# A change to a kernel

A Trainium2 kernel in raw Bass. Each change is traced through the code before it is run; then its result is given, and at the end why.

## The inputs

From the reference program:

~~~python
kernel_name = 'mk_decoder_preln_d2_seqx_r8_7fca3c'
~~~

The reference program's inputs, by name, type and shape:

~~~text
x: float32 [4, 256, 128]
ctx_1024: float32 [4, 256, 128]
mask_BxS2_ik0: int32 [4, 256]
L0_attn_wq: float32 [128, 128]
L0_attn_wk: float32 [128, 128]
L0_attn_wv: float32 [128, 128]
L0_xattn_Wq: float32 [128, 128]
L0_xattn_Wk: float32 [128, 128]
L0_xattn_Wv: float32 [128, 128]
L0_xattn_Wo: float32 [128, 128]
L0_xattn_W_bias: float32 [256, 256]
L0_ffn_w_gate: float32 [8, 128]
L0_ffn_w_in: float32 [8, 512, 128]
L0_ffn_w_out: float32 [8, 128, 512]
L1_attn_Wq: float32 [128, 128]
L1_attn_bq: float32 [128]
L1_attn_Wk: float32 [128, 128]
L1_attn_bk: float32 [128]
L1_attn_Wv: float32 [128, 128]
L1_attn_bv: float32 [128]
L1_attn_Wo: float32 [128, 128]
L1_attn_bo: float32 [128]
L1_xattn_WQ: float32 [128, 128]
L1_xattn_WK: float32 [128, 128]
L1_xattn_WV: float32 [128, 128]
L1_xattn_WO: float32 [128, 128]
L1_ffn_Wg: float32 [4, 128, 4]
L1_ffn_bg: float32 [4, 4]
L1_ffn_W1: float32 [4, 128, 512]
L1_ffn_b1: float32 [4, 512]
L1_ffn_W2: float32 [4, 512, 128]
L1_ffn_b2: float32 [4, 128]
~~~

## The kernel

This version passes the check below. Parts that the changes do not touch are left out, as marked.

~~~python
import concourse.bass as bass
from concourse import mybir
from contextlib import ExitStack
B, T, D = 4, 256, 128
H, DH = 16, 8
P = 128
NT = B * T // P
TPB = T // P
HALF = B * T // 2
HPG = 4
G = H // HPG
QUAD = P // HPG
MAXROW = 3 * DH
E0, F0 = 8, 512
E1, F1, R1 = 4, 512, 4
FC = F1 // P
# ... lines 17 to 20 left out
class OwnOrder:
    def __init__(self, engine, semaphore):
        self.engine, self.semaphore, self.base, self.n = engine, semaphore, 0, 0
    def mark(self, instruction):
        instruction.then_inc(self.semaphore, 1)
        self.n += 1
    def wait(self):
        self.engine.wait_ge(self.semaphore, self.base + self.n)
    def step(self, instruction):
        self.mark(instruction)
        self.wait()
    def loop(self, i, first, per):
        self.outer, self.per = self.base + self.n - first * per, per
        self.base, self.n = i * per + self.outer, 0
    def end(self, i):
        assert self.n == self.per, self.n
        self.base, self.n = self.outer + i * self.per, 0
def decoder_kernel(nc, w, out):
# ... lines 39 to 42 left out
    with ctx:
        def sb(name, shape, dt=f32):
            return ctx.enter_context(nc.sbuf_tensor(name, shape, dt))
# ... lines 46 to 48 left out
        ident = sb("ident", [P, P])
# ... lines 50 to 72 left out
        selr = sb("selr", [P, 2, G, 2, P], f32r)
# ... lines 74 to 83 left out
        w0 = sb_early("w0", [P, 5, D])
        ctxT = sb_early("ctxT", [P, B * T])
        wctx = sb_early("wctx", [P, 4, D])
        wx0 = sb_early("wx0", [P, 2, D])
        wbiasT = sb_early("wbiasT", [P, TPB, T])
        expbT = sb_early("expbT", [P, TPB, T])
        ek_ekv = sb_early("ek_ekv", [P, 2, TPB, B, D])
        v_tok = sb_early("v_tok", [P, NT, D])
        ctx_max = sb_early("ctx_max", [P, TPB, D])
        early.close()
        w1hi = sb("w1hi", [P, E1, F1], f32r)
# ... lines 95 to 101 stand in the diff
        vare = sb("vare", [P, NT])
        xn = sb("xn", [P, NT, D])
        xnT = sb("xnT", [P, B * T])
        big = sb("big", [P, 8192])
        bigr = sb("bigr", [P, 8192], f32r)
        ps = ctx.enter_context(nc.psum_tensor("ps", [P, 8, 512], f32))
        w1f = wo0[:, 0:E1, :, :].rearrange("p e c d -> p e (c d)")
        w2f = wi0[:, 0:E1, :, :]
        sel = big[:, 4096:6144].rearrange("p (a g i m) -> p a g i m", a=2, g=G, i=2)
        ek, ekv = ek_ekv[:, 0, :, :, :], ek_ekv[:, 1, :, :, :]
        rot1 = (big[:, 0:1024].rearrange("p (a n) -> p a n", a=2),
# ... lines 113 to 116 left out
        qk = sb("qk", [P, G, 2, T], f32r)
        km = bigr[:, 4096:8192].rearrange("p (h t) -> p h t", h=H)
        vaug = sb("vaug", [P, TPB, H, QUAD])
        nmax = sb("nmax", [P, TPB, G, P])
        prob = big[:, 0:4096].rearrange("p (s n) -> p s n", s=8)
        oT = big[:, 6144:7168].rearrange("p (g t) -> p g t", g=G)
# ... lines 123 to 152 left out
        selh = sb("selh", [P, NT * E0])
        lsel = sb("lsel", [P, NT * E0])
        half_sum = sb("half_sum", [P, NT])
        dif = sb("dif", [P, NT * E0])
        cw = sb("cw", [P, NT * E0])
# ... lines 158 to 160 left out
        gates = nc.dram_tensor("gates", (2, E1, HALF), f32, kind="Internal").ap()
        S = {}
        def s(name):
            if name not in S:
                S[name] = sem(name)
            return S[name]
# ... lines 167 to 172 left out
        def wait(engine, semaphore, value):
            if not isinstance(value, int) or value > 0:
# ... lines 175 to 204 left out
        def _(sp):
            def load(name, dst, src):
                sp.dma_start(dst, src).then_inc(s("ld_" + name), 16)
# ... lines 208 to 236 left out
            def padded_keys(L, between=lambda n: None):
                for n in range(B * G):
                    b, g = n // G, n % G
                    if n < 2:
                        continue
                    if b == 0:
                        sp.wait_ge(s(L + "_stkev"), g + 3)
                    else:
                        sp.wait_ge(s(L + "_kev"), 2 * (b - 1) + g // 2 + 1)
                        sp.wait_ge(s(L + "_s"), H * (b - 1) + HPG * g + HPG)
                    for j in range(HPG):
                        rows = slice(QUAD * j, QUAD * j + QUAD)
                        sp.dma_start(km[rows, HPG * g + j, :].bitcast(f32), qk[rows, g, 1, :].bitcast(f32)
                                     ).then_inc(s(L + "_km%d" % g), 16)
                    between(n)
            sp.wait_ge(s("const"), 6)
            padded_keys("at0", lambda n: expert_weights(n - G) if G <= n < G + E0 else None)
            sp.wait_ge(s("we_pe"), E0)
            load("w1", w1f, w["w1"])
            load("w1", w2f, w["w2"])
# ... lines 257 to 265 stand in the diff
            for hf in range(2):
                n = slice(4 * hf, 4 * hf + 4)
                sp.wait_ge(s("final"), hf + 1)
                sp.dma_start(rows[:, n, :], x[:, n, :]).then_inc(s("stored"), 16)
            sp.wait_ge(s("stored"), 32)
        @block.gpsimd
        def _(pool):
            own = OwnOrder(pool, s("pool_own"))
            pool.sem_inc(s("ff1_pad"), 2)
            pool.memset(halfs[:, :], -0.5).then_inc(s("const"), 1)
# ... lines 276 to 282 left out
            def rstds(L, hf):
                n = slice(*ln_tiles(L, hf))
                pool.wait_ge(s("ln_mv"), ln(L, NT) + n.stop)
                own.step(pool.tensor_scalar(vare[:, n], mv[:, n, 1], LN_EPS, None, ALU.add))
                pool.tensor_tensor(rstd[:, n], vare[:, n], halfs[:, n], ALU.pow).then_inc(s("ln_rstd"), 1)
            def head_values(L, vals, b, g):
                pool.wait_ge(s(L + "_pv"), G * b + g + 1)
# ... lines 290 to 296 left out
            for n, a in enumerate((1, 0)):
                pool.wait_ge(s("at0_rot"), 4 + 2 * (n + 1))
                pool.tensor_tensor(rot1[0][:, a, T:2 * T], rot1[0][:, a, T:2 * T], rot2[0][:, a, T:2 * T], ALU.add
                                   ).then_inc(s("at0_sum1"), 1)
            def second_keys(L, before):
                pool.wait_ge(*before)
                pool.wait_ge(s(L + "_stkev"), 4)
                for j in range(HPG):
                    rows = slice(QUAD * j, QUAD * j + QUAD)
                    pool.tensor_copy(km[rows, HPG + j, :], qk[rows, 1, 1, :].bitcast(f32)).then_inc(s("keys1"), 1)
# ... lines 307 to 313 left out
            for g in range(G):
                head_values("at0", v_tok, 0, g)
            pool.wait_ge(s("ld_rope"), 16)
            for n, a in enumerate((1, 0)):
                for part, rows in enumerate((rot1[1], rot2[1])):
                    pool.wait_ge(s("at0_raw"), 2 * n + part + 1)
                    halves = rows[:, a, :].rearrange("p (b t) -> p b t", b=2)
                    own.mark(pool.tensor_tensor(halves, halves, rope[:, part:part + 1, :].broadcast_to([P, 2, T]),
                                                ALU.mult))
                own.wait()
                pool.tensor_tensor(rot1[1][:, a, :], rot1[1][:, a, :], rot2[1][:, a, :], ALU.add).then_inc(s("at0_sum1"), 1)
            for n, a in enumerate((1, 0)):
                pool.wait_ge(s("at0_hi"), 4 + n + 1)
                pool.tensor_tensor(qlo[:, a, HALF:2 * HALF], rot1[1][:, a, :], qhi[:, a, HALF:2 * HALF].bitcast(f32),
# ... lines 328 to 333 left out
            for b in range(1, B):
                for g in range(G):
                    head_values("at0", v_tok, b, g)
                    if b == 1 and g >= G - TPB:
                        context_differences(g - (G - TPB))
# ... lines 339 to 343 left out
            pool.tensor_tensor(ekv, ek, ekv, ALU.mult).then_inc(s("ctx_ekv"), 1)
# ... lines 345 to 347 left out
            def ratios(hf):
                c = slice(hf * HALF, hf * HALF + HALF)
                pool.wait_ge(s("xa0_rec"), hf + 1)
                pool.wait_ge(s("xa0_dne"), 2 * hf + 2)
                pool.tensor_tensor(ratio[:, c], ratio[:, c], weights[:, c], ALU.mult).then_inc(s("xa0_rat"), 1)
# ... lines 353 to 367 left out
            for n in range(NT):
                pool.wait_ge(s("ff0_pa"), n + 1)
                pool.wait_ge(s("ff0_pd"), n + 1)
                pool.tensor_tensor(prod[:, n % 2, 0:4, :], prod[:, n % 2, 0:4, :], prod[:, n % 2, 4:8, :], ALU.add
# ... lines 372 to 378 left out
            pool.tensor_tensor(x[:, :, :], x[:, :, :], bo1[:, :].unsqueeze(1).broadcast_to([P, NT, D]), ALU.add
# ... lines 380 to 402 left out
            def round_(r):
                for u in range(2 * E1):
                    U, hf = 2 * E1 * r + u, u // E1
                    c = slice(hf * HALF, hf * HALF + HALF)
                    pool.wait_ge(s("ff1_cmb"), 2 + U + 1)
                    pool.wait_ge(s("ff1_pad"), 2 + U)
                    pool.tensor_tensor(cur[:, c], cur[:, c], yw[:, u % 2, :], ALU.add).then_inc(s("ff1_pad"), 1)
            with pool.Fori(0, R1) as r:
                round_(r)
        @block.scalar
        def _(act):
# ... lines 414 to 420 stand in the diff
            def evacuate_xnT(L, hf, bank=None):
                act.wait_ge(s("ln_xT"), ln(L, 2) + hf + 1)
                a, z = ln_tiles(L, hf)
                act.activation(xnT[:, a * P:z * P], ps[:, bank or 6 + hf, 0:(z - a) * P], ACT.Copy
                               ).then_inc(s("ln_xnT"), 1)
            def context(n, bank):
                b, jt = n // TPB, n % TPB
                act.wait_ge(s("ctx_pe"), n + 1)
                act.activation(ek_ekv[:, :, jt, b, :], ps[:, bank, 0:2 * D].rearrange("p (a d) -> p a d", a=2), ACT.Copy)
                act.activation(v1_tok[:, n, :], ps[:, bank, 2 * D:3 * D], ACT.Copy).then_inc(s("ctx_ev"), 1)
            def self_values(hf, bank):
                act.wait_ge(s("at0_v"), hf + 1)
                act.activation(v_tok[:, 4 * hf:4 * hf + 4, :], ps[:, bank, :].rearrange("p (n d) -> p n d", d=D),
                               ACT.Copy).then_inc(s("at0_vev"), 1)
            def raw_projection(n):
                k = (2, 3, 0, 1)[n]
                act.wait_ge(s("at0_qk"), 4 + n + 1)
                act.activation((rot1[1], rot2[1])[k % 2][:, k // 2, :], ps[:, LATE_BANKS[n], :], ACT.Copy
                               ).then_inc(s("at0_raw"), 1)
            def rotated(ready, a, cols, source):
                act.wait_ge(*ready)
                act.activation(qhi[:, a, cols], source, ACT.Copy).then_inc(s("at0_hi"), 1)
            def evacuate_first_stacks(L):
# ... lines 444 to 446 left out
                for j in (1, 3):
                    rows = slice(QUAD * j, QUAD * j + QUAD)
                    act.activation(km[rows, j, :], ps[rows, FIRST_KEYS, T:2 * T], ACT.Identity,
                                   bias=one_row[rows, :]).then_inc(s(L + "_stkev"), 1)
                for g in range(1, G):
# ... lines 452 to 454 left out
            def evacuate_queries(L, b, g):
                act.wait_ge(s(L + "_qst"), G * (b - 1) + g + 1)
# ... lines 457 to 478 left out
            def rotated_late():
                for n, a in enumerate((1, 0)):
                    rotated((s("at0_sum1"), 2 + n + 1), a, slice(HALF, 2 * HALF), rot1[1][:, a, :])
# ... lines 482 to 490 left out
            def evacuate_aft_sums(hf):
                c = slice(hf * HALF, hf * HALF + HALF)
                act.wait_ge(s("xa0_dn"), 2 * hf + 1)
                act.activation(weights[:, c], ps[:, 2 * hf, :], ACT.Copy).then_inc(s("xa0_dne"), 1)
                act.wait_ge(s("xa0_dn"), 2 * hf + 2)
                act.activation(ratio[:, c], ps[:, 2 * hf + 1, :], ACT.Copy, scale=0.5).then_inc(s("xa0_dne"), 1)
            def attention(L, causal, beside, early):
                def slot(k, b):
# ... lines 499 to 508 left out
                    if head := lagging(k, b, 7):
                        bb, h = head
                        act.wait_ge(s(L + "_s"), H * bb + h + 1)
                        if h % HPG == 0:
                            act.wait_ge(s(L + "_pv"), G + G * bb + h // HPG - 1)
# ... lines 514 to 516 left out
                    if k in (1, 9) and b >= 1:
                        gg = k // 8
                        act.wait_ge(s(L + "_pv"), G + G * (b - 1) + 2 * gg + 2)
                        act.activation(oT[:, 2 * gg:2 * gg + 2, :], ps[:, 4, :].rearrange("p (g t) -> p g t", g=2),
                                       ACT.Copy).then_inc(s(L + "_oT"), 1)
                    if causal and k == 14 and b >= 1:
                        act.wait_ge(s(L + "_onT"), b)
                        act.activation(oNT[:, :, :], ps[:, 7, 0:TPB * P].rearrange("p (t n) -> p t n", t=TPB),
                                       ACT.Copy).then_inc(s(L + "_onTev"), 1)
# ... lines 526 to 531 left out
            for hf in range(2):
                evacuate_xnT("xa0", hf)
                act.wait_ge(s("xa0_q"), hf + 1)
                act.activation(gate_q[:, hf * HALF:hf * HALF + HALF], ps[:, 4 + hf, :], ACT.Tanh, scale=0.5
                               ).then_inc(s("xa0_th"), 1)
            for k in range(2):
                act.wait_ge(s("we_pe"), 4 * (k + 1))
                act.activation(we0[:, 4 * k:4 * k + 4, :], ps[:, 4 + k, :].rearrange("p (e d) -> p e d", d=D),
                               ACT.Copy).then_inc(s("we_ev"), 1)
            for hf in range(2):
                evacuate_xnT("ff0", hf)
            for hf in range(2):
                act.wait_ge(s("ctx_k1"), hf + 1)
                act.activation(k1hi[:, hf * HALF:hf * HALF + HALF], ps[:, 6 + hf, :], ACT.Copy).then_inc(s("ctx_hi"), 1)
            act.wait_ge(s("ctx_vm"), 1)
            act.activation(vmean[:, :, :], ps[:, 5, :].rearrange("p (b d) -> p b d", b=B), ACT.Copy
                           ).then_inc(s("ctx_vme"), 1)
            def rounded_weights(experts):
                for e in experts:
                    act.activation(w1hi[:, e, :], w1f[:, e, :], ACT.Copy)
                    act.activation(w2hi[:, e, :, :], w2f[:, e, :, :], ACT.Copy).then_inc(s("w1_hi"), 1)
# ... lines 553 to 555 left out
            act.activation(dif[:, :], dif[:, :], ACT.Tanh).then_inc(s("ff0_th"), 1)
            act.wait_ge(s("ff0_cw"), 1)
            for n in range(NT):
# ... lines 559 to 561 left out
                for e in range(E0 // 2):
                    last = act.activation(prod[:, n % 2, e, :], ps[:, 2 * (n % 2), e * D:e * D + D], ACT.Copy,
                                          scale=cw[:, n * E0 + e:n * E0 + e + 1])
                last.then_inc(s("ff0_pa"), 1)
            rounded_weights(range(1, E1))
            def turned_values(b):
# ... lines 568 to 570 left out
                for t in range(TPB):
                    for z in range(2):
                        last = act.activation(rv[:, b % 2, t, z * D:z * D + D], ps[:, 1, t * D:t * D + D], ACT.Copy,
# ... lines 574 to 578 left out
            def complements(b):
# ... lines 580 to 582 left out
                act.activation(qk1c[:, b % 2, :, :], qk1[:, b % 2, :, :], ACT.Copy, scale=-1.0, bias=1.0
                               ).then_inc(s("at1_cmp"), 1)
            def queries(b, a):
# ... lines 586 to 588 left out
                act.activation(qT[:, b % 2, a, :, :, :], ps[:, QT + a, :].rearrange("p (t z n) -> p t z n", t=TPB, z=2),
                               ACT.Copy).then_inc(s("at1_qTe"), 1)
            def result(b):
                act.wait_ge(s("at1_aT"), b + 1)
                act.activation(attT.rearrange("p (t l b) -> p b t l", t=TPB, b=B)[:, b, :, :], ps[:, OUT:OUT + TPB, AT:AT + P],
                               ACT.Copy).then_inc(s("at1_aTe"), 1)
# ... lines 595 to 621 left out
            def rounded_queries(part, bank, at=0):
                act.wait_ge(s("xa1_q"), part + 1)
                a, z = ln_tiles("xa1", part)
                act.activation(qhi[:, 0, a * P:z * P], ps[:, bank, at:at + (z - a) * P], ACT.Copy).then_inc(s("xa1_hi"), 1)
            evacuate_xnT("xa1", 0, 6)
            rounded_queries(0, 0)
            evacuate_first_stacks("xa1")
            def gelus(U, u, chunks=range(FC)):
                for c in chunks:
                    n = FC * U + c
                    act.wait_ge(s("ff1_up"), n + 1)
                    if c == 0:
                        act.wait_ge(s("ff1_dn"), U + 1)
                    act.activation(ghi[:, u % 2, c, :], ps[:, c, :], ACT.Gelu_apprx_tanh, bias=b1[:, u % E1, c:c + 1])
                    act.activation(ps[:, c, :], ps[:, c, :], ACT.Gelu_apprx_tanh,
                                   bias=b1[:, u % E1, c:c + 1]).then_inc(s("ff1_gel"), 1)
# ... lines 638 to 666 stand in the diff
            gelus(1, 1, range(3))
            evacuate_xnT("ff1", 1, 6)
            gelus(1, 1, (3,))
            round_(0, False, 1)
            with act.Fori(1, R1 - 1) as r:
                round_(r, False)
            round_(R1 - 1, True)
        @block.vector
        def _(dve):
            own = OwnOrder(dve, s("dve_own"))
            v = nc.vector
            for L in ("at0", "xa1"):
                dve.sem_inc(s(L + "_red"), 2)
                dve.sem_inc(s(L + "_mrg"), 1)
                dve.sem_inc(s(L + "_on"), 1)
                dve.sem_inc(s(L + "_res"), TPB)
            dve.sem_inc(s("ff1_glo"), 4)
            dve.sem_inc(s("ff1_cmb"), 2)
            def ln_stats(L, hf):
                tiles = range(*ln_tiles(L, hf))
                own.wait()
                for n in tiles:
                    own.mark(v.bn_stats(stats[:, n, :], x[:, n, :]))
                own.wait()
                for n in tiles:
                    v.bn_aggr(mv[:, n, :], stats[:, n, :]).then_inc(s("ln_mv"), 1)
            def ln_normalise(L, hf):
                dve.wait_ge(s("ln_rstd"), ln(L, 2) + hf + 1)
                for n in range(*ln_tiles(L, hf)):
                    v.tensor_scalar(xn[:, n, :], x[:, n, :], mv[:, n, 0:1], rstd[:, n:n + 1], ALU.subtract, ALU.mult
# ... lines 697 to 703 left out
            def rotate(b, a):
                c = slice(b * T, b * T + T)
                for part_, dst in enumerate((rot1[0], rot2[0])):
                    dve.wait_ge(s("at0_qk"), 2 * (1 - a) + part_ + 1)
                    v.tensor_tensor(dst[:, a, c], ps[:, 2 * a + part_, c], rope[:, part_, :], ALU.mult
                                    ).then_inc(s("at0_rot"), 1)
            def rotated_sum(n, a):
                dve.wait_ge(s("at0_rot"), 2 * (n + 1))
                v.tensor_tensor(rot1[0][:, a, 0:T], rot1[0][:, a, 0:T], rot2[0][:, a, 0:T], ALU.add
# ... lines 713 to 729 left out
            def reciprocal_weights(hf):
                c = slice(hf * HALF, hf * HALF + HALF)
                dve.wait_ge(s("xa0_dne"), 2 * hf + 1)
                v.reciprocal(weights[:, c], weights[:, c]).then_inc(s("xa0_rec"), 1)
            def first_keys(L):
                dve.wait_ge(s(L + "_stk"), 1)
                for j in (0, 2):
                    rows = slice(QUAD * j, QUAD * j + QUAD)
                    v.tensor_scalar(km[rows, j, :], ps[rows, FIRST_KEYS, T:2 * T], one_row[rows, :], None, ALU.add
                                    ).then_inc(s("keys0"), 1)
            def attention(L, causal, next_layer, beside={}, early={}):
                def slot(k, b):
# ... lines 742 to 751 left out
                    if b < B:
                        dve.wait_ge(s(L + "_mx"), H * b + k + 1)
                        g, j = k // HPG, k % HPG
                        col = QUAD * j + MAXROW
                        if causal:
                            dve.wait_ge(s(L + "_red"), H * b + k + 1)
                            for t in range(TPB):
                                at, n = place(t) * T, (t + 1) * P
                                last = v.tensor_tensor_reduce(
                                    masked[:, k % 2, 0:2, :] if t else masked[:, k % 2, 2:3, :],
                                    ps[:, k % 2, at:at + n].rearrange("p (c q) -> p c q", q=P),
                                    later[:, TPB - 1 - t:TPB, :], 1.0, -3.0e38, ALU.add, ALU.max,
# ... lines 764 to 769 left out
                    if k % HPG == 1 and (group := lagging(k, b, 5)):
                        bb, g = group[0], group[1] // HPG
                        dve.wait_ge(s(L + "_t"), G * bb + g + 1)
                        v.tensor_tensor(qk[:, g, 0, :], qk[:, g, 0, :].bitcast(f32), ps[:, 5, 0:T],
                                        ALU.subtract if causal else ALU.add).then_inc(s(L + "_mrg"), 1)
# ... lines 775 to 777 left out
                    if causal and k == 15 and p >= 0:
                        dve.wait_ge(s(L + "_wo"), p + 1)
                        xb = x[:, ds(TPB * p, TPB), :]
                        v.tensor_tensor(xb, xb, ps[:, 7, 0:TPB * D].rearrange("p (t d) -> p t d", t=TPB), ALU.add
                                        ).then_inc(s(L + "_res"), TPB)
                def outputs(b, t):
                        dve.wait_ge(s(L + "_o"), TPB * b + t + 1)
                        o = ps[:, 7, :].rearrange("p (h c) -> p h c", c=QUAD)
                        own.step(v.reciprocal(rs[:, t, :].unsqueeze(2), o[:, :, DH:DH + 1]))
                        on = v.tensor_tensor(oN[:, t, :].rearrange("p (h d) -> p h d", d=DH), o[:, :, 0:DH],
                                             rs[:, t, :].unsqueeze(2).broadcast_to([P, H, DH]), ALU.mult)
                        if causal:
                            own.step(on)
                            own.step(v.tensor_tensor(odif[:, t:t + 1, :], vmean[:, ds(b, 1), :], oN[:, t:t + 1, :],
                                                     ALU.subtract))
                            v.scalar_tensor_tensor(oN[:, t, :], odif[:, t, :], maskf[:, ds(TPB * b + t, 1)],
                                                   oN[:, t, :], ALU.mult, ALU.add).then_inc(s(L + "_on"), 1)
                        else:
                            on.then_inc(s(L + "_on"), 1)
                            dve.wait_ge(s(L + "_on"), 1 + TPB * b + t + 1)
                            xb = x[:, ds(TPB * b + t, 1), :]
                            v.tensor_tensor(xb, xb, oN[:, t:t + 1, :], ALU.add).then_inc(s(L + "_res"), 1)
# ... lines 800 to 805 stand in the diff
            ln_stats("xa0", 1)
            reciprocal_weights(1)
            ln_normalise("xa0", 1)
            for hf in range(2):
                c = slice(hf * HALF, hf * HALF + HALF)
                dve.wait_ge(s("xa0_th"), hf + 1)
                dve.wait_ge(s("xa0_rat"), hf + 1)
                v.scalar_tensor_tensor(yT[:, c], gate_q[:, c], 1.0, ratio[:, c], ALU.add, ALU.mult
                                       ).then_inc(s("xa0_y"), 1)
            for hf in range(2):
                dve.wait_ge(s("xa0_o"), hf + 1)
                xb = x[:, 4 * hf:4 * hf + 4, :]
                v.tensor_tensor(xb, xb, ps[:, hf, :].rearrange("p (n d) -> p n d", d=D), ALU.add
# ... lines 819 to 821 left out
            def gates_before(lps, bias, tie, n, E):
                m = n * E
                lv, lv3 = lg[:, 0:m], lg[:, 0:m].rearrange("p (n e) -> p n e", e=E)
                if bias is None:
                    own.step(v.tensor_copy(lv3, lps))
                else:
                    own.step(v.tensor_tensor(lv3, lps, bias, ALU.add))
# ... lines 829 to 832 left out
                own.mark(v.tensor_tensor(gt4, other, this, ALU.is_gt))
                own.step(v.tensor_tensor(eq4, other, this, ALU.is_equal))
                own.step(v.tensor_tensor(eq4, eq4, tie.unsqueeze(1).broadcast_to([P, n, E, E]), ALU.mult))
                own.step(v.tensor_tensor(gt4, gt4, eq4, ALU.add))
                own.step(v.tensor_reduce(rank[:, 0:m], gt[:, 0:m * E].rearrange("p (m f) -> p m f", f=E), AX.X, ALU.add))
                own.step(v.tensor_scalar(selh[:, 0:m], rank[:, 0:m], 2.0, 0.5, ALU.is_lt, ALU.mult))
                own.step(v.tensor_tensor(lsel[:, 0:m], selh[:, 0:m], lv, ALU.mult))
                own.step(v.tensor_reduce(half_sum[:, 0:n], lsel[:, 0:m].rearrange("p (n e) -> p n e", e=E), AX.X, ALU.add))
                return v.tensor_tensor(dif[:, 0:m].rearrange("p (n e) -> p n e", e=E), lv3,
# ... lines 842 to 849 left out
            v.scalar_tensor_tensor(cw[:, :], dif[:, :], 1.0, selh[:, :], ALU.add, ALU.mult).then_inc(s("ff0_cw"), 1)
            dve.wait_ge(s("ff0_cw"), 1)
            for n in range(NT + 1):
                if n < NT:
                    dve.wait_ge(s("ff0_y"), n + 1)
                    v.tensor_tensor(prod[:, n % 2, 4:8, :], ps[:, 2 * (n % 2) + 1, :].rearrange("p (e d) -> p e d", d=D),
                                    cw[:, n * E0 + 4:n * E0 + 8].unsqueeze(2).broadcast_to([P, E0 // 2, D]), ALU.mult
                                    ).then_inc(s("ff0_pd"), 1)
                if n >= 1:
                    m = n - 1
                    dve.wait_ge(s("ff0_ps"), m + 1)
                    v.tensor_reduce(yT[:, m * D:m * D + D], prod[:, m % 2, 0:4, :].rearrange("p e d -> p d e"), AX.X, ALU.add
                                    ).then_inc(s("ff0_red"), 1)
                    dve.wait_ge(s("ff0_red"), m + 1)
                    own.mark(v.tensor_tensor(x[:, m, :], x[:, m, :], yT[:, m * D:m * D + D], ALU.add))
                    if m == NT // 2:
                        ln_stats("at1", 0)
            def k1_rest():
                for hf in range(2):
                    c = slice(hf * HALF, hf * HALF + HALF)
# ... lines 870 to 877 left out
            def project(b):
# ... lines 879 to 883 left out
                own.step(v.tensor_reduce(mxq[:, i, 0:TPB, :], heads, AX.X, ALU.max))
# ... lines 885 to 887 left out
            def normalise(b):
# ... lines 889 to 892 left out
                own.step(v.tensor_reduce(sums, heads, AX.X, ALU.add))
                own.step(v.reciprocal(sums, sums))
                v.tensor_tensor(heads, heads, sums.unsqueeze(3).broadcast_to([P, TPB, 2 * H, DH]), ALU.mult
                                ).then_inc(s("at1_nrm"), 1)
            def blocks(b):
                if b >= 1:
                    dve.wait_ge(s("at1_out"), b)
                for a in range(2):
                    dve.wait_ge(s("at1_kv"), 2 * b + a + 1)
                    halves = bd[:, a, :].rearrange("p (z c) -> p z c", z=2)
                    v.tensor_tensor(halves[:, :, 0:D], ps[:, KV + a, 0:2 * D].rearrange("p (z c) -> p z c", z=2),
                                    diag[:, :].unsqueeze(1).broadcast_to([P, 2, D]), ALU.mult)
                    last = v.tensor_tensor(halves[:, :, D:D + H],
                                           ps[:, KV + a, 2 * D:2 * D + 2].unsqueeze(2).broadcast_to([P, 2, H]),
                                           diag_h[:, :].unsqueeze(1).broadcast_to([P, 2, H]), ALU.mult)
                last.then_inc(s("at1_bd"), 1)
            def outputs(b):
# ... lines 910 to 913 left out
                own.step(v.tensor_scalar(den[:, :, :, :], both[:, :, :, D:D + H], Z_EPS, None, ALU.max))
                own.step(v.reciprocal(den[:, :, :, :], den[:, :, :, :]))
                for t in range(TPB):
                    own.mark(v.tensor_tensor(att2[:, t, :, :].rearrange("p a (h d) -> p a h d", d=DH),
                                             both[:, t, :, 0:D].rearrange("p a (h d) -> p a h d", d=DH),
                                             den[:, t, :, :].unsqueeze(3).broadcast_to([P, 2, H, DH]), ALU.mult))
                own.wait()
                v.tensor_tensor(att[:, b % 2, :, :], att2[:, :, 0, :], att2[:, :, 1, :], ALU.add).then_inc(s("at1_att"), 1)
# ... lines 922 to 938 left out
            def projected_sum(part):
# ... lines 940 to 942 left out
                own.mark(v.tensor_tensor(xb, xb, ps[:, KV + a // 4, a % 4 * D:(a % 4 + z - a) * D]
                                         .rearrange("p (n d) -> p n d", d=D), ALU.add))
                ln_stats("xa1", part)
            def queries_rest(part, bank, at=0):
# ... lines 947 to 949 left out
                v.tensor_tensor(qlo[:, 0, c], ps[:, bank, at:at + (z - a) * P], qhi[:, 0, c].bitcast(f32), ALU.subtract
                                ).then_inc(s("xa1_lo"), 1)
            def constants():
                dve.wait_ge(s("ld_ff1"), 5 * 16)
                own.mark(v.tensor_scalar(maskf[:, :], mask_i[:, :], 0, None, ALU.not_equal))
                own.wait()
# ... lines 956 to 961 left out
            cur = xnT
            def split_cur(hf):
                c = slice(hf * HALF, hf * HALF + HALF)
                own.step(v.tensor_copy(xhi[:, c], cur[:, c]))
                v.tensor_tensor(xlo[:, c], cur[:, c], xhi[:, c].bitcast(f32), ALU.subtract).then_inc(s("ff1_xs"), 1)
            def gate_a(Hf, r, bank=7):
                dve.wait_ge(s("ff1_lg"), Hf + 1)
                gates_before(ps[:, bank, 0:4 * E1].rearrange("p (n e) -> p n e", e=E1),
                             bg1[:, ds(r, 1), :].broadcast_to([P, 4, E1]), tie1[:, :, :], 4, E1
                             ).then_inc(s("ff1_dif"), 1)
# ... lines 972 to 982 stand in the diff
                    dve.wait_ge(s("ff1_gel"), n + 1)
                    if c == 0:
                        dve.wait_ge(s("ff1_dn"), U + 1)
                    v.tensor_tensor(glo[:, u % 2, c, :], ps[:, c, :], ghi[:, u % 2, c, :].bitcast(f32), ALU.subtract
                                    ).then_inc(s("ff1_glo"), 1)
            def combine(U, u, r):
                dve.wait_ge(s("ff1_dn"), 2 + U + 1)
                if u % E1 == 0:
                    dve.wait_ge(s("ff1_cwb%d" % (u // E1)), 16 * (r + 1))
                dve.wait_ge(s("ff1_pad"), U + 1)
                v.scalar_tensor_tensor(yw[:, u % 2, :], ps[:, 4 + u % 2, :], b2[:, u % E1:u % E1 + 1], cwb[:, u, :],
                                       ALU.add, ALU.mult).then_inc(s("ff1_cmb"), 1)
            def add_experts(hf):
                dve.wait_ge(s("fin_T"), hf + 1)
                xb = x[:, 4 * hf:4 * hf + 4, :]
                v.tensor_tensor(xb, xb, ps[:, hf, :].rearrange("p (n d) -> p n d", d=D), ALU.add).then_inc(s("final"), 1)
            def round_(r, last, u0=0):
                U0, H0 = 2 * E1 * r, 2 * r
                for u in range(u0, 2 * E1):
                    if u == 1:
                        dve.wait_ge(s("ff1_pad"), U0 + 2)
                        split_cur(1)
                    if u == 5 and not last:
                        dve.wait_ge(s("ff1_pad"), U0 + 2 + E1)
                        split_cur(0)
# ... lines 1008 to 1016 stand in the diff
                    if u == 0:
                        gate_a(H0 + 1, r)
# ... lines 1019 to 1025 stand in the diff
            ln_stats("ff1", 1)
            split_gelus(0, 0, (3,))
            split_gelus(1, 1, (0,))
            ln_normalise("ff1", 1)
            split_gelus(1, 1, (1, 2, 3))
            combine(0, 0, 0)
            dve.wait_ge(s("ln_xnT"), ln("ff1", 2) + 2)
# ... lines 1033 to 1042 stand in the diff
                own.end(R1 - 1)
            round_(R1 - 1, True)
            add_experts(1)
        @block.tensor
        def _(pe):
            for L in ("at0", "xa1"):
                pe.sem_inc(s(L + "_pv"), G)
            pe.sem_inc(s("ff1_dn"), 2)
            def transpose_xn(L, hf, bank=None):
                for i, n in enumerate(range(*ln_tiles(L, hf))):
                    pe.wait_ge(s("ln_xn"), ln(L, NT) + n + 1)
                    last = pe.transpose(ps[:, bank or 6 + hf, i * P:i * P + P], xn[:, n, :], ident[:, :])
                last.then_inc(s("ln_xT"), 1)
            def context(n, bank):
                pe.matmul(ps[:, bank, 0:3 * D], ctxT[:, n * P:n * P + P], wctx[:, 0:3, :], start=True, stop=True
                          ).then_inc(s("ctx_pe"), 1)
            def rotary_projection(hf, n, bank):
                pe.matmul(ps[:, bank, :], w0[:, (2, 3, 0, 1)[n], :], xnT[:, hf * HALF:hf * HALF + HALF],
                          start=True, stop=True).then_inc(s("at0_qk"), 1)
            def self_values(hf, bank):
                for n in range(4):
                    tile = 4 * hf + n
                    last = pe.matmul(ps[:, bank, n * D:n * D + D], xnT[:, tile * P:tile * P + P], w0[:, 4, :],
# ... lines 1066 to 1083 left out
            def attention(L, causal, k_hi, k_lo, batch_ready, before_first, aft_sums=None, beside={}, early={}):
                sides = ((qhi[:, 0, :], qlo[:, 0, :]), (k_hi, k_lo))
                def stack_side(b, g, side, bank, half, rows):
                    c, o = slice(b * T, b * T + T), ps[:, bank, half * T:half * T + T]
                    pe.matmul(o, selr[rows, side, g, 0, :], sides[side][0][rows, c], start=True, stop=False)
                    return pe.matmul(o, selr[rows, side, g, 1, :], sides[side][1][rows, c], start=False, stop=True)
                def first_stacks():
                    pe.wait_ge(*batch_ready[0])
                    for g in range(G):
                        rows = slice(QUAD * g, QUAD * g + QUAD)
                        stack_side(0, g, 0, FIRST_BANKS[g], 0, rows)
                        stack_side(0, g, 1, FIRST_BANKS[g] if g else FIRST_KEYS, 1, rows).then_inc(s(L + "_stk"), 1)
                def stack_queries(b, g):
                    if g % 2 == 0:
                        pe.wait_ge(s(L + "_kev"), 2 * (b - 1) + g // 2 + 1)
                    else:
                        pe.wait_ge(s(L + "_qev"), G * (b - 1) + g)
                    stack_side(b, g, 0, 6, 0, slice(0, P)).then_inc(s(L + "_qst"), 1)
                def stack_keys(b, g):
                    if g == 0:
                        if b in batch_ready:
                            pe.wait_ge(*batch_ready[b])
                        if b == 1:
                            pe.wait_ge(s(L + "_stkev"), G + 2)
                        else:
                            pe.wait_ge(s(L + "_qev"), G * (b - 1))
                    if g == 2:
                        pe.wait_ge(s(L + "_qev"), G * (b - 1) + 2)
# ... lines 1112 to 1114 left out
                def max_scores(b, h):
# ... lines 1116 to 1124 left out
                    elif h % HPG == 0:
                        pe.wait_ge(s(L + "_km%d" % g), copied(g, b))
                        if b > 0:
                            pe.wait_ge(s(L + "_qev"), G * (b - 1) + g + 1)
# ... lines 1129 to 1135 left out
                def exp_scores(b, h):
                    if h % HPG == 0:
                        pe.wait_ge(s(L + "_mrg"), 1 + G * b + h // HPG + 1)
# ... lines 1139 to 1150 left out
                def transposed_maxima(b, g):
                    if b == 0 and g == 0:
                        pe.wait_ge(s(L + "_stkev"), G + 2)
                    pe.wait_ge(s(L + "_red"), 2 + H * b + HPG * g + HPG)
                    pe.wait_ge(s(L + "_mrg"), G * b + g + 1)
                    for t in range(TPB):
                        last = pe.transpose(ps[:, 5, t * P:t * P + P], nmax[:, place(t), g, :], ident[:, :])
                    last.then_inc(s(L + "_t"), 1)
                def values(b, g):
                    pe.wait_ge(s(L + "_vaug"), G * b + g + 1)
# ... lines 1161 to 1166 left out
                    for t in range(TPB):
                        for j in range(HPG):
                            h = HPG * g + j
                            first = P if causal and t else 0
                            last = pe.matmul(ps[QUAD * j:QUAD * j + QUAD, 4, (g % 2) * T + first:(g % 2) * T + T],
# ... lines 1172 to 1174 left out
                def token_rows(b, t):
# ... lines 1176 to 1180 left out
                    for g in range(G):
                        last = pe.transpose(ps[:, 7, g * P:g * P + P], oT[:, g, t * P:t * P + P], ident[:, :])
                    last.then_inc(s(L + "_o"), 1)
                def projected(b, k):
                    if k == 14:
                        pe.wait_ge(s(L + "_on"), 1 + TPB * b + TPB)
                        for t in range(TPB):
                            last = pe.transpose(ps[:, 7, t * P:t * P + P], oN[:, t, :], ident[:, :])
# ... lines 1189 to 1258 left out
            for hf in range(2):
                transpose_xn("xa0", hf)
                pe.wait_ge(s("ln_xnT"), ln("xa0", 2) + hf + 1)
                pe.matmul(ps[:, 4 + hf, :], wx0[:, 0, :], xnT[:, hf * HALF:hf * HALF + HALF], start=True, stop=True
# ... lines 1263 to 1284 left out
            for hf in range(2):
                pe.matmul(ps[:, 6 + hf, :], wctx[:, 3, :], ctxT[:, hf * HALF:hf * HALF + HALF], start=True, stop=True
# ... lines 1287 to 1329 left out
            def turned_queries(b, a):
# ... lines 1331 to 1334 left out
                rows = (qk1, qk1c)[a]
                for t in range(TPB):
                    last = pe.matmul(ps[:, QT + a, t * 2 * P:(t + 1) * 2 * P], rows[:, b % 2, t, 0:D], turn[:, t, :, :],
                                     start=True, stop=True)
                last.then_inc(s("at1_qT"), 1)
            def keys_values(b, a):
                if b >= 1:
                    pe.wait_ge(s("at1_bd"), b)
                rows = (qk1, qk1c)[a]
                for t in range(TPB):
                    last = pe.matmul(ps[:, KV + a, 0:2 * D + 2], rows[:, b % 2, t, D:2 * D], rv[:, b % 2, t, :],
# ... lines 1346 to 1369 left out
            def feature_rows(b):
                pe.wait_ge(s("at1_att"), b + 1)
                for t in range(TPB):
                    last = pe.transpose(ps[:, OUT + t, AT:AT + P], att[:, b % 2, t, :], ident[:, :])
# ... lines 1374 to 1395 left out
                    last = pe.matmul(ps[:, KV + hf, n * D:n * D + D], attT[:, r * P:r * P + P], wo1[:, :],
                                     start=True, stop=True)
                last.then_inc(s("at1_wo"), 1)
            pe.wait_ge(s("ld_xa1"), 48)
            def query_projection(part, bank, at=0):
                a, z = ln_tiles("xa1", part)
                pe.wait_ge(s("ln_xnT"), ln("xa1", 2) + part + 1)
                pe.matmul(ps[:, bank, at:at + (z - a) * P], wx1[:, 0, :], xnT[:, a * P:z * P], start=True, stop=True
                          ).then_inc(s("xa1_q"), 1)
            transpose_xn("xa1", 0, 6)
# ... lines 1406 to 1422 stand in the diff
                logits(0, 0, 0, 6)
            def up(U, u, chunks=range(FC)):
                u = u % (2 * E1)
                hf, e = u // E1, u % E1
                c = slice(hf * HALF, hf * HALF + HALF)
                for k in chunks:
                    pe.wait_ge(s("ff1_glo"), FC * U + k + 1)
                    f = slice(k * P, k * P + P)
                    pe.matmul(ps[:, k, :], w1hi[:, e, f], xhi[:, c], start=True, stop=False)
                    pe.matmul(ps[:, k, :], w1lo[:, e, f], xhi[:, c], start=False, stop=False)
                    pe.matmul(ps[:, k, :], w1hi[:, e, f], xlo[:, c], start=False, stop=True).then_inc(s("ff1_up"), 1)
            def first_tokens():
                pe.wait_ge(s("xa1_red"), 2 + H * B)
                transpose_xn("ff1", 0, 1)
            def first_up():
                pe.wait_ge(s("w1_lo"), 2 * E1)
                pe.wait_ge(s("ff1_xs"), 1)
                up(0, 0, (0, 1))
# ... lines 1441 to 1447 stand in the diff
            attention("xa1", True, k1hi[:, :], k1lo[:, :], {0: (s("xa1_lo"), 1), 1: (s("xa1_lo"), 2), 2: (s("xa1_lo"), 3)}, lambda: None,
                      beside={1: first_tokens, 4: first_logits, 7: first_up, 9: rest_up,
                              12: lambda: up(1, 1, (0,)), 15: lambda: up(1, 1, (1, 2, 3))},
                      early={0: lambda: transpose_xn("xa1", 1, 2), 1: lambda: query_projection(1, 2, T),
                             3: late_tokens, 5: lambda: query_projection(2, 7),
                             6: lambda: pe.wait_ge(s("xa1_lo"), 2)})
            def down(U, u):
                e = u % E1
                pe.wait_ge(s("ff1_cmb"), U + 1)
                o = ps[:, 4 + u % 2, :]
# ... lines 1458 to 1461 left out
                    last = pe.matmul(o, w2hi[:, e, k, :], glo[:, u % 2, k, :], start=False, stop=(k == FC - 1))
                last.then_inc(s("ff1_dn"), 1)
            def tokens_first(hf):
                pe.wait_ge(s("ff1_pad"), 2 + 2 * E1 * R1 - (1 - hf) * E1)
                pe.wait_ge(s("ff1_glo"), 4 + FC * 2 * E1 * R1)
                for n in range(4):
                    tile = 4 * hf + n
                    last = pe.transpose(ps[:, hf, n * P:n * P + P], cur[:, tile * P:tile * P + P], ident[:, :])
                last.then_inc(s("fin_T"), 1)
            def round_(r, last, u0=0):
# ... lines 1472 to 1488 stand in the diff
                    if u == 0:
                        pe.wait_ge(s("ff1_pad"), U0 + 2)
                        logits(H0 + 1, 1, r)
                    if u == 4 and not last:
# ... lines 1493 to 1499 stand in the diff
            pe.wait_ge(s("ln_xnT"), ln("ff1", 2) + 2)
            logits(1, 1, 0)
            down(1, 1)
            round_(0, False, 2)
            with pe.Fori(1, R1 - 1) as r:
                round_(r, False)
            round_(R1 - 1, True)
            tokens_first(1)
def shape_constants():
    import numpy as np
    f = np.float32
    c = {"ident": np.eye(P, dtype=f)}
# ... lines 1512 to 1516 left out
    sel = np.zeros((P, 2, G, 2, P), f)
    for g in range(G):
        for j in range(HPG):
            for d in range(DH):
                src = (HPG * g + j) * DH + d
                for side, parts in enumerate(((0, 1, 0), (0, 0, 1))):
                    for copy, part in enumerate(parts):
                        sel[src, side, g, part, QUAD * j + DH * copy + d] = 1
    c["sel"] = sel
    c["one_row"] = (np.arange(P) % QUAD == MAXROW).astype(f).reshape(P, 1)
# ... lines 1527 to 1579 left out
~~~

## The check

Each version is built for the chip and then run in the instruction-level simulator with its race detector on. The run must end, and the outputs must be finite and agree with the reference within bounds. A version can fail by a data race, a semaphore race, a deadlock, NaN or inf, wrong values, a read of memory that it has not written, or a refusal by the build. The simulator fills memory that was never written with NaN and refuses most reads of bytes that still belong to an earlier tile. The race detector takes semaphore waits and drains, with what follows from them, as order. Queue order serves between TensorE's matmuls and transposes, except in the row-tile case below; on another engine it does not order a compute instruction's write after an earlier compute instruction's read, whatever the distance. It also counts as data races, when nothing orders them, two engines on one PSUM bank and 32-partition quadrant, reads included; two matmuls from different row tiles of one tiling mode into one bank and quadrant; and two Pool instructions in which different Q7 cores both read or both write the same 16 partitions, the cores being counted from each operand's start partition. A wait on an engine's compute instruction covers its earlier compute instructions. Most reads of SBUF or PSUM bytes last written under another tensor's name are refused, padding included.

## Change 1, to the kernel above

~~~diff
--- before.py
+++ after.py
@@ -95,7 +95,8 @@
         w1lo = sb("w1lo", [P, E1, F1], f32r)
         w2hi = sb("w2hi", [P, E1, FC, D], f32r)
         w2lo = sb("w2lo", [P, E1, FC, D], f32r)
-        cwT = sb("cwT", [E1, 2, HALF])
+        cwq = sb("cwq", [P, QUAD])
+        cwt = sb("cwt", [P, 2, QUAD])
         stats = sb("stats", [P, NT, 6])
         mv = sb("mv", [P, NT, 2])
         rstd = sb("rstd", [P, NT])
@@ -257,9 +258,13 @@
             padded_keys("xa1")
             for Hf in range(2 * R1):
                 hf = Hf % 2
-                sp.wait_ge(s("ff1_ctev"), 1 + Hf + 1)
-                sp.dma_start(gates[hf], cwT[:, hf, :]).then_inc(s("ff1_gates"), 16)
-                sp.wait_ge(s("ff1_gates"), 16 * (Hf + 1))
+                sp.wait_ge(s("ff1_cwt"), Hf + 1)
+                for j in range(P // QUAD):
+                    rows = gates[hf].rearrange("e (n j r) -> j (e n) r", j=P // QUAD, r=QUAD)[j]
+                    sp.dma_start(rows, cwt[QUAD * j:QUAD * j + 4 * E1, hf, :]).then_inc(s("ff1_gates"), 16)
+                sp.wait_ge(s("ff1_gates"), 64 * (Hf + 1))
+                if Hf == 0:
+                    sp.wait_ge(s("xa1_pv"), G + G * B)
                 sp.dma_start(cwb[:, E1 * hf:E1 * hf + E1, :], gates[hf].partition_broadcast(P)
                              ).then_inc(s("ff1_cwb%d" % hf), 16)
             rows = out.rearrange("(n p) d -> p n d", p=P)
@@ -414,7 +419,6 @@
             for L in ("at0", "xa1"):
                 act.sem_inc(s(L + "_exp"), 2)
                 act.sem_inc(s(L + "_oT"), 1)
-            act.sem_inc(s("ff1_ctev"), 1)
             for name, dst, src in (("ident", ident[:, :], "ident"), ("ctx", ctxT[:, :], "ctxT"),
                                    ("ctx", wctx[:, :, :], "wctx")):
                 act.dma_start(dst, w[src]).then_inc(s("ld_" + name), 16)
@@ -638,29 +642,19 @@
             def gate_tanh(Hf):
                 act.wait_ge(s("ff1_dif"), Hf + 1)
                 act.activation(dif[:, 0:4 * E1], dif[:, 0:4 * E1], ACT.Tanh).then_inc(s("ff1_th"), 1)
-            def gate_rows(Hf, hf, bank=7):
-                act.wait_ge(s("ff1_ct"), Hf + 1)
-                act.activation(cwT[:, hf, :], ps[0:E1, bank, :], ACT.Copy).then_inc(s("ff1_ctev"), 1)
             def round_(r, last, u0=0):
                 U0, H0 = 2 * E1 * r, 2 * r
                 for u in range(u0, 2 * E1):
-                    if u == 3:
-                        gate_rows(H0 + 1, 1)
-                    if u == 7 and not last:
-                        gate_rows(H0 + 2, 0)
                     if not (last and u == 7):
                         gelus(U0 + u + 1, u + 1)
                     if u == 1:
                         gate_tanh(H0 + 1)
                     if u == 5 and not last:
                         gate_tanh(H0 + 2)
-            def first_gate_rows():
-                gate_rows(0, 0, 6)
-                gelus(0, 0, (1,))
             attention("xa1", True,
                       {2: lambda: evacuate_xnT("ff1", 0, 1),
                        6: lambda: act.activation(warm[:, :], one_row[:, :], ACT.Gelu_apprx_tanh),
-                       7: lambda: gate_tanh(0), 9: lambda: gelus(0, 0, (0,)), 10: first_gate_rows,
+                       7: lambda: gate_tanh(0), 9: lambda: gelus(0, 0, (0,)), 10: lambda: gelus(0, 0, (1,)),
                        12: lambda: gelus(0, 0, (2,)), 15: lambda: gelus(0, 0, (3,))},
                       {1: lambda: evacuate_xnT("xa1", 1, 2), 2: lambda: rounded_queries(1, 2, T),
                        4: lambda: evacuate_xnT("xa1", 2, 7), 6: lambda: rounded_queries(2, 7)})
@@ -800,6 +794,7 @@
                 first_keys(L)
                 pipelined(slot, beside, early)
                 dve.wait_ge(s(L + "_res"), TPB * B + TPB)
+            own.mark(v.memset(cwq[:, :], 0.0))
             dve.wait_ge(s("const"), 6)
             dve.wait_ge(s("ld_sel"), 32)
             attention("at0", False, "xa0")
@@ -972,11 +967,13 @@
             def first_split():
                 dve.wait_ge(s("ln_xnT"), ln("ff1", 2) + 1)
                 split_cur(0)
-            def gate_b(Hf):
+            def gate_b(Hf, hf):
                 m = 4 * E1
                 dve.wait_ge(s("ff1_th"), Hf + 1)
-                v.scalar_tensor_tensor(cw[:, 0:m], dif[:, 0:m], 1.0, selh[:, 0:m], ALU.add, ALU.mult
-                                       ).then_inc(s("ff1_cwd"), 1)
+                own.step(v.scalar_tensor_tensor(cwq[:, 0:m].rearrange("p (e n) -> p n e", n=4),
+                                                dif[:, 0:m].rearrange("p (n e) -> p n e", e=E1), 1.0,
+                                                selh[:, 0:m].rearrange("p (n e) -> p n e", e=E1), ALU.add, ALU.mult))
+                v.transpose(cwt[:, hf, :], cwq[:, :]).then_inc(s("ff1_cwt"), 1)
             def split_gelus(U, u, chunks=range(FC)):
                 for c in chunks:
                     n = FC * U + c
@@ -1008,9 +1005,9 @@
                     if not (last and u == 7):
                         split_gelus(U0 + u + 1, u + 1)
                     if u == 1:
-                        gate_b(H0 + 1)
+                        gate_b(H0 + 1, 1)
                     if u == 5 and not last:
-                        gate_b(H0 + 2)
+                        gate_b(H0 + 2, 0)
                     if last and u == 7:
                         add_experts(0)
                     combine(U0 + u, u, r)
@@ -1019,7 +1016,7 @@
                     if u == 4 and not last:
                         gate_a(H0 + 2, r + 1)
             attention("xa1", True, "ff1",
-                      {3: first_split, 5: lambda: gate_a(0, 0, 6), 9: lambda: gate_b(0),
+                      {3: first_split, 5: lambda: gate_a(0, 0, 6), 9: lambda: gate_b(0, 0),
                        11: lambda: split_gelus(0, 0, (0,)), 12: lambda: split_gelus(0, 0, (1, 2))},
                       {0: lambda: ln_normalise("xa1", 1), 2: lambda: queries_rest(1, 2, T),
                        3: lambda: ln_normalise("xa1", 2), 6: lambda: queries_rest(2, 7), 8: constants})
@@ -1033,10 +1030,10 @@
             split_cur(1)
             gate_a(1, 0)
             split_gelus(2, 2)
-            gate_b(1)
+            gate_b(1, 1)
             combine(1, 1, 0)
             round_(0, False, 2)
-            per = 2 * 1 + 2 * 9
+            per = 2 * 1 + 2 * 9 + 2 * 1
             with dve.Fori(1, R1 - 1) as r:
                 own.loop(r, 1, per)
                 round_(r, False)
@@ -1406,17 +1403,13 @@
             query_projection(0, 0)
             cur = xnT
             def logits(Hf, hf, r, bank=7):
-                pe.wait_ge(s("ff1_ctev"), Hf + 1)
+                if not isinstance(Hf, int) or Hf > 0:
+                    pe.wait_ge(s("ff1_cwt"), Hf)
                 for n in range(4):
                     tile = 4 * hf + n
                     last = pe.matmul(ps[:, bank, n * E1:n * E1 + E1], cur[:, tile * P:tile * P + P],
                                      wg1[:, ds(r, 1), :], start=True, stop=True)
                 last.then_inc(s("ff1_lg"), 1)
-            def gate_rows(Hf, bank=7):
-                pe.wait_ge(s("ff1_cwd"), Hf + 1)
-                for n in range(4):
-                    last = pe.transpose(ps[0:E1, bank, n * P:n * P + P], cw[:, n * E1:n * E1 + E1], ident[:, :])
-                last.then_inc(s("ff1_ct"), 1)
             def first_logits():
                 pe.wait_ge(s("ld_ff1"), 5 * 16)
                 pe.wait_ge(s("ln_xnT"), ln("ff1", 2) + 1)
@@ -1441,7 +1434,6 @@
             def rest_up():
                 pe.wait_ge(s("xa1_exp"), 2 + H * B)
                 up(0, 0, (2, 3))
-                gate_rows(0, 6)
             def late_tokens():
                 pe.wait_ge(s("xa1_stkev"), G + 2)
                 transpose_xn("xa1", 2, 7)
@@ -1472,17 +1464,11 @@
                 U0, H0 = 2 * E1 * r, 2 * r
                 for u in range(u0, 2 * E1):
                     if u == 3:
-                        pe.wait_ge(s("ff1_ctev"), 1 + H0 + 2)
                         pe.wait_ge(s("ff1_xs"), H0 + 2)
                     if u == 7 and not last:
-                        pe.wait_ge(s("ff1_ctev"), 1 + H0 + 3)
                         pe.wait_ge(s("ff1_xs"), H0 + 3)
                     if not (last and u == 7):
                         up(U0 + u + 1, u + 1)
-                    if u == 2:
-                        gate_rows(H0 + 1)
-                    if u == 6 and not last:
-                        gate_rows(H0 + 2)
                     if last and u == 7:
                         tokens_first(0)
                     down(U0 + u, u)
@@ -1493,7 +1479,7 @@
                         pe.wait_ge(s("ff1_pad"), U0 + 2 + E1)
                         logits(H0 + 2, 0, r + 1)
             down(0, 0)
-            pe.wait_ge(s("ff1_ctev"), 2)
+            pe.wait_ge(s("ff1_cwt"), 1)
             transpose_xn("ff1", 1, 6)
             up(2, 2)
             pe.wait_ge(s("xa1_res"), TPB + TPB * B)
~~~

### Trace

1. Hunks in order.
 - Allocation: `cwT` [4, 2, 512] goes. `cwq` [128, 32] and `cwt` [128, 2, 32] come, so later tensors move down.
 - SP: waits `ff1_cwt`, stores four blocks per half round into `gates`, waits 64 per half round, and for Hf=0 adds an `xa1_pv` wait.
 - ACT: the `ff1_ctev` preset and the `gate_rows` evacuations of banks 6 and 7 go.
 - DVE: a memset of `cwq`, a new `gate_b`, and `per` grows by 2.
 - PE: `logits` waits `ff1_cwt`. The `gate_rows` transposes and `ff1_ctev` waits go, and the wait before `transpose_xn("ff1", 1, 6)` changes.

2. Space and placement. `cwT` took 4096 B per partition and the new pair takes 128 + 256 = 384 B, so the total shrinks. `stats` and its followers move down 3712 B. Can they now lie on early tensors that are still live? The printed early tensors sum to 2560+4096+2048+1024+2048+2048+8192+4096+1024 = 27136 B. The four arrays from `w1hi` to `w2lo` take 32768 B, so `cwq` starts 5632 B past the printed early end. Lines 74 to 83 are left out and could hold more early tensors, so this is a small remaining doubt.

3. Layout. `cwq` viewed `"p (e n) -> p n e"` puts expert e, tile n in column 4e+n. The Trainium skill (VectorE page) says the DVE transpose turns independent 32×32 blocks. Hence `cwt[32j+4e+n, hf, r]` is the gate of partition 32j+r in tile n. The DRAM view `"e (n j r) -> j (e n) r"` has n stride 128, count 4, and e stride 512 = 4·128, so (e n) merges to 16 rows of stride 128. The source is 16 partitions × 32. Example: j=1, e=2, n=3, r=5 reads partition 43, column 5, and writes gates[hf][2, 3·128+32+5], which is token 421 of the half. Correct.

4. Unwritten columns. The transpose reads all 32 columns of `cwq`, while `gate_b` writes only 16. `own.mark(v.memset(cwq[:, :], 0.0))` fills all of them first, and the `own.wait()` calls of later `ln_stats` cover it. Outputs 16..31 of each quadrant are written but never stored. Operands are fp32 in SBUF. The skill gives no dtype limit for this transpose.

5. DVE read after write and write after read. The write of `cwq` is an `own.step`, so the transpose sees finished data. Does the next write of `cwq` wait for the previous transpose? Queue order would not serve. Between `gate_b(0, 0)` and `gate_b(1, 1)` comes `gate_a(1, 0)` with nine own marks and eight own waits. In a round the order is gate_a (u=0), gate_b (u=1), gate_a (u=4), gate_b (u=5). Each such wait is on a later DVE instruction and so covers the transpose. The step also orders the reads of `dif` and `selh` before the next `gates_before` writes them.

6. Own count. A middle round makes `split_cur` 2 × 1, `gates_before` 2 × 9 and `gate_b` 2 × 1, which is 22. `per = 2 * 1 + 2 * 9 + 2 * 1` is 22, so the assertion holds. The nine are: lg, gt, eq, eq·tie, sum, rank, selh, lsel, half_sum. The early memset only raises `base + n` evenly, since `loop` derives `outer` from it.

7. `ff1_cwt` counts. Hf=0 comes in attention and Hf=1 after it. Round 0 from u=2 gives Hf=2, rounds 1 and 2 give 3 to 6, and round 3 gives 7 at u=1. That makes eight, matching SP's eight trips. DMA increments: four per trip at 16 each, waited as 64, 128, ..., 512. The next trip's stores issue only after the full count, so no partial sum can satisfy a wait.

8. Reuse of `cwt[:, hf]`. The SP order is stores, full wait, broadcast DMA, then the `ff1_cwb` increment. `gate_b(2, 0)` at u=5 follows `combine(0, 0, 0)`, which waited cwb0 ≥ 16, so the stores of Hf=0 have finished reading. `gate_b(3, 1)` at u=1 of round 1 follows combine at u=4 of round 0, which waited cwb1 ≥ 16. The same chain orders the rewrite of `gates[hf]` after the broadcast read it.

9. Reuse of `cwb`. The Hf=2 broadcast overwrites experts 0..3. Its trigger is the transpose at u=5, which comes after combines 0..4 in DVE order, and a wait on it covers them. Hf=3 triggers at u=1 of the next round, after combine 7 of the previous one. Both are closed.

10. First write of `cwb`. Its definition is in left-out lines and may alias attention storage such as `prob`. The old path went through ACT at slot 10, after ACT's k=9 wait `G + G * (b - 1) + 2 * gg + 2`, which for b=B is G+G·B. The new trigger on DVE at slot 9 comes earlier. SP restores the bound with `sp.wait_ge(s("xa1_pv"), G + G * B)`: 4+16=20, the final value, so every values matmul is done, and with it the exponentials it consumed. The last ACT oT copy is no longer covered, but oT lies at big 6144:7168. If `cwb` lies over `prob`, it does not reach there. Can the wait hang? SP alone waits there, its key copies are already issued, and `combine(0, 0, 0)` comes after attention, so no cycle forms.

11. PSUM bank 7. `logits(Hf)` writes it and `gate_a(Hf)` reads it. The next `logits` waits `ff1_cwt` ≥ Hf, which is the transpose of `gate_b(Hf-1)`, later than that read on DVE. With Hf=1 the wait is ≥ 1, and the printed `xa1_res` wait covers attention's use. For r=1, `logits(3)` waits ≥ 3, given at u=5 of round 0, and `logits(4)` waits ≥ 4, given at DVE u=1. Neither depends on PE work that comes later.

12. PSUM bank 6. `logits(0, 0, 0, 6)` formerly waited a preset value of 1, which was already met, so skipping it loses nothing. `transpose_xn("ff1", 1, 6)` waits `ff1_cwt` ≥ 1, after `gate_a(0, 0, 6)` read the bank. ACT no longer touches it there.

13. Lost waits at PE u=3 and u=7. `up` writes banks 0..3 and reads `xhi`/`xlo`. The `ff1_xs` waits stay (H0+2, H0+3), and the bank waits through `ff1_glo` stay. Rewriting `cur` on Pool needs `ff1_cmb`, which follows `ff1_dn` of a down issued after the logits. No hazard appears. ACT's tanh is still bounded by `ff1_dif` and `ff1_th`. No printed waiter on `ff1_ct`, `ff1_cwd` or `ff1_ctev` survives.

14. Weighing. No fault was found. The riskiest new access is the earlier first write of `cwb`, closed by the `xa1_pv` wait. Next is the rewrite of `cwt`, closed by the `ff1_cwb` wait in `combine`. Remaining doubt lies in the hidden early tensors, the place of `cwb`, and the builder's handling of the merged DRAM view. The forecast is a pass.

Verdict before the run: it passes the check (chance of passing: 84 in 100).

### Result

The version passed the check. It also gave the right result on a Trainium2 chip.

## Why change 1 passed

A near version failed with a data race:

~~~text
RaceCondition: Single-core race (core 0)
WRITE(big) without proper synchronization with prior op READ(big) which is PE instruction #1298, but this WRITE is only synchronized with PE instructions through #1291. The current op is SDMA packets on HWDGE queue of SP (qSPDynamicHW) engines 0,1,2,3,4,5,6,7,8,9,10,11,12,13,14,15 (#151 on engine 0).
Prior Instruction I-5547 :  PE Matmult wait:S[xa1_sel]>=64 out=[dt.float32@ps_set+2304:[[4096, 32], [1, 256]]] in=[dt.float32@big_set+2304:[[8192, 128], [1, 256]], dt.float32@vaug_set+384:[[1024, 128], [1, 32]]] start_tensor_calc=True stop_tensor_calc=False tile_size=(128, 32) tile_position=(0, 0) 
[cut]
~~~

From that version to this one:

~~~diff
--- before.py
+++ after.py
@@ -264,4 +264,6 @@
                     sp.dma_start(rows, cwt[QUAD * j:QUAD * j + 4 * E1, hf, :]).then_inc(s("ff1_gates"), 16)
                 sp.wait_ge(s("ff1_gates"), 64 * (Hf + 1))
+                if Hf == 0:
+                    sp.wait_ge(s("xa1_pv"), G + G * B)
                 sp.dma_start(cwb[:, E1 * hf:E1 * hf + E1, :], gates[hf].partition_broadcast(P)
                              ).then_inc(s("ff1_cwb%d" % hf), 16)
~~~

The riskiest place is the first broadcast into `cwb`. The old gate path ran through ACT at slot 10, after ACT's k=9 wait had seen `xa1_pv` at G + G·B. The new path runs through DVE's `gate_b(0, 0)` at slot 9, which waits only for the tanh and for DVE's own write of `cwq`, and whose transpose then raises `ff1_cwt`. SP could therefore reach the broadcast while attention was still using `big`.

The near version lacked only the `Hf == 0` wait. Its message names an SP-queue SDMA write of `big` against a PE read of `big` at element 2304. Recounted, 2304 = 4·512 + 256, which is `prob` slot 4, second half. The `vaug` offset 384 is head 12 in the first token block, and the output at `ps` 2304 is bank 4, second half, so this is a values matmul of the last group. The message does not name the destination. It is likely `cwb`, whose declaration is left out, since the added wait stands directly before that DMA.

`sp.wait_ge(s("xa1_pv"), G + G * B)` waits for 4 + 16 = 20: the PE preset of G plus one increment for each of the 16 groups. All values matmuls have then read `prob`. Later broadcasts follow on the same SP stream. The deciding rule, from the stated check, is that a write needs a semaphore path after an earlier read on another engine.

The trace in hindsight. The forecast was right. Step 10 decided it: it found that the trigger moved from ACT to DVE, computed 20, and named the `xa1_pv` wait as the guard.

Step 10 rested on a guess that `cwb` lies over `prob`; the near version's message makes that likely. Step 2 left open whether hidden early tensors reach past 27136 B, and step 14 whether the merged DRAM view is accepted. The pass settles the second for this version: the build took the view and the values matched. On the first it shows only that no race or stale read appeared in the moved buffers. The recounts of steps 6 (22 own marks), 7 (eight trips) and 8 agree with the code.

To carry over. When a handoff that triggers a DMA moves from one engine to another, list what the old engine had already waited for, and check that the DMA's issuer still waits for every reader of any storage the destination may share.
